# A change to a kernel

A Trainium2 kernel in Tile for eight cores. Each change is traced through the code before it is run; then its result is given, and at the end why.

## The inputs

From the reference program:

~~~python
kernel_name = 'mk_conv_preact_d1_conv_nchw384_r2_6287c4'
_drawn_inputs = setup_float32
def setup_float32(seed: int=0):
    np.random.seed(seed)
    _w = jnp.asarray
    def _rec_inputs():
        import jax
        import jax.numpy as jnp
        _gk = jax.random.key(0)
        x = -0.0001538 + 1 * jax.random.normal(jax.random.fold_in(_gk, 1), (16, 192, 32, 32), jnp.float32)
        return x
    x = _rec_inputs()
    def _L0_conv_setup():
        import jax, jax.numpy as jnp
        import numpy as np
        DIM = 192
        DIM_HEAD = 32
        NUM_HEAD = DIM // DIM_HEAD
        SCALE = DIM_HEAD ** (-0.5)
        key = jax.random.key(0)
        k1, k2, k3, k4 = jax.random.split(key, 4)
        x = jax.random.normal(k1, (16, DIM, 32, 32), dtype=jnp.float32)
        qkv_w = jax.random.normal(k2, (3 * DIM, DIM), dtype=jnp.float32) * DIM ** (-0.5)
        proj_w = jax.random.normal(k3, (DIM, DIM), dtype=jnp.float32) * DIM ** (-0.5)
        proj_b = jax.random.normal(k4, (DIM,), dtype=jnp.float32) * 0.01
        return {'x': x, 'qkv_w': qkv_w, 'proj_w': proj_w, 'proj_b': proj_b}
    _L0_conv_all = _L0_conv_setup()
    _L0_conv_in = {k: v for k, v in _L0_conv_all.items() if k in ('qkv_w', 'proj_w', 'proj_b')}
    del _L0_conv_all
    return {'x': x, 'L0_conv_qkv_w': _L0_conv_in['qkv_w'], 'L0_conv_proj_w': _L0_conv_in['proj_w'], 'L0_conv_proj_b': _L0_conv_in['proj_b']}
def setup_float32(seed=0):
    import zlib
    import numpy as np
    out = dict(_drawn_inputs(seed))
    spreads = {}
    factors = {'L0_conv_proj_b': 6.007}
    for name, (base, spread) in spreads.items():
        noise = np.random.default_rng([zlib.crc32(name.encode()), seed]).standard_normal(out[name].shape)
        drawn = base * np.exp(spread * noise) if base else spread * noise
        out[name] = jnp.asarray(drawn.astype(out[name].dtype))
    for name, factor in factors.items():
        out[name] = (out[name] * factor).astype(out[name].dtype)
    return out
def setup_inputs():
    return {k: jnp.asarray(v).astype(jnp.bfloat16) for k, v in setup_float32(0).items()}
~~~

## The kernel

This version passes the check below.

~~~python
import numpy as np
import ml_dtypes
from concourse import mybir
from concourse.libnrt import PhysicalAddress, get_dma_mask_from_physical, logical_to_physical_core_id
BF16 = mybir.dt.bfloat16
F32 = mybir.dt.float32
ACT = mybir.ActivationFunctionType
ALU = mybir.AluOpType
AX = mybir.AxisListType
ENG = mybir.EngineType
NB = 2
H = 96
N = 1024
QC = 256
KB = 8
NG = 8
LAG = 3
PAIRED = (3, 5)
UNPAIRED = (0, 1, 6, 7)
ND = 3 * (len(PAIRED) + len(UNPAIRED))
SCALE = 32 ** -0.5
EPS = 1e-5
def input_shard_spec():
    return {"x": (("core_a", "core_b", "hbm"), None, None, None)}
def _constants():
    bf = np.zeros((128, 128 + 96), np.float32)
    bf[:, 0:128] = np.eye(128)
    for j in range(3):
        bf[:, 128 + 42 * j:128 + 42 * j + (10, 10, 12)[j]] = 1.0
    g = np.zeros((128, 2 * 96 + 32), np.float32)
    for p in range(128):
        for c in range(192):
            if c // 6 == p // 4:
                g[p, c] = 1.0 / 6.0
    g[96:128, 192:224] = np.eye(32)
    return np.concatenate([bf.astype(ml_dtypes.bfloat16), g.view(ml_dtypes.bfloat16)], axis=1)
def kernel(tc, ins, outs):
    nc = tc.nc
    x, wqkv, wp, pb = (ins["x"], ins["L0_conv_qkv_w"], ins["L0_conv_proj_w"], ins["L0_conv_proj_b"])
    out = outs[0]
    cst_d = nc.inline_tensor(_constants(), name="cst")
    xv = x.rearrange("b (h p) a w -> b p h (a w)", h=2)
    outv = out.rearrange("(r b) (h p) a w -> b h p r (a w)", b=2, h=2)
    with (
        tc.sbuf_pool(name="const", bufs=1) as cp,
        tc.sbuf_pool(name="big", bufs=1) as bp,
        tc.sbuf_pool(name="work", bufs=2) as wk,
        tc.sbuf_pool(name="ptp", bufs=8) as ptp,
        tc.sbuf_pool(name="psp", bufs=4) as psp,
        tc.psum_pool(name="sps", bufs=2) as sps,
        tc.psum_pool(name="odps", bufs=1) as odps,
        tc.psum_pool(name="otps", bufs=1) as otps,
    ):
        recv = [bp.tile([H, 8, 512], BF16, name=f"recv{g}") for g in range(NG)]
        with tc.collective(
            replica_groups=[list(range(8))], shared_outs=[r[:] for r in recv], sems=NG
        ) as cc:
          with tc.manual_schedule():
            xt = [bp.tile([H, 2, N], BF16, name=f"x{b}") for b in range(NB)]
            wn = cp.tile([H, 6, 192], BF16, name="wn")
            wpn = cp.tile([H, 2, 192], BF16, name="wpn")
            cst = cp.tile([128, 224 + 448], BF16, name="cst_s")
            cbf = cst[:, 0:224]
            cg = cst[:, 224:672].bitcast(F32)
            pbt = cp.tile([H, 2], BF16, name="pbt")
            xs = [bp.tile([128, 1536], BF16, name=f"xs{b}") for b in range(NB)]
            epst = cp.tile([H, 1], F32, name="epst")
            nc.gpsimd.memset(epst[:], EPS)
            zero = cp.tile([128, 512], BF16, name="zero")
            nc.vector.memset(zero[:], 0.0)
            nc.scalar.preload_act_table_set("natural_log_exp_and_others")
            xsv = x.rearrange("b c a w -> b (c a w)").rearrange("b (p f) -> b p f", p=128)
            nc.sync.dma_start(out=xs[0][:], in_=xsv[0])
            nc.scalar.dma_start(out=cst[:], in_=cst_d[:, :])
            nc.sync.dma_start(out=wn[:].rearrange("p k c -> p (k c)"), in_=wqkv.rearrange("(p k) c -> p (k c)", p=H))
            nc.sync.dma_start(out=xt[0][:], in_=xv[0])
            nc.sync.dma_start(out=wpn[:].rearrange("p k c -> p (k c)"), in_=wp.rearrange("(p k) c -> p (k c)", p=H))
            nc.sync.dma_start(out=xs[1][:], in_=xsv[1])
            nc.sync.dma_start(out=xt[1][:], in_=xv[1])
            nc.sync.dma_start(out=pbt[:], in_=pb.rearrange("(k p) -> p k", p=H))
            ident = cbf[:H, 0:96]
            wt = cp.tile([H, 2, 576], BF16, name="wt")
            wpt = cp.tile([H, 2, 192], BF16, name="wpt")
            xn = [bp.tile([H, 2, N], BF16, name=f"xn{b}") for b in range(NB)]
            gstat = [bp.tile([128, 2, 2], F32, name=f"gs{b}") for b in range(NB)]
            bst = [bp.tile([128, 3, 6], F32, name=f"bst{b}") for b in range(NB)]
            def gn_stats(b, c):
                nc.vector.bn_stats(out=bst[b][:, c, :], in_=xs[b][:, c * 512:(c + 1) * 512])
            def gn_aggr(b, n):
                m = gstat[b][:, 0, :]
                nc.vector.bn_aggr(out=m, in_=bst[b][:, 0:n])
                nc.vector.scalar_tensor_tensor(out=m[:, 1:2], in0=m[:, 0:1], scalar=m[:, 0:1], in1=m[:, 1:2],
                                               op0=ALU.mult, op1=ALU.add)
            def gn_sums_act(b):
                junk = wk.tile([128, 2, 512], BF16, name="gnjunk", bufs=1)
                m = gstat[b][:, 1, :]
                nc.scalar.activation(out=junk[:, 0], in_=xs[b][:, 1024:1536], func=ACT.Copy, scale=1.0 / 1024, accum_out=m[:, 0:1])
                nc.scalar.activation(out=junk[:, 1], in_=xs[b][:, 1024:1536], func=ACT.Square, scale=1.0 / 32, accum_out=m[:, 1:2])
            def gn_coeffs(b):
                ps = otps.tile([H, 2, 2], F32, name="oth")
                n = 2 if b == 0 else 1
                for hh in range(2):
                    for k in range(n):
                        nc.tensor.matmul(out=ps[:, hh, :], lhsT=cg[:, hh * 96:hh * 96 + 96],
                                         rhs=gstat[b][:, k, :], start=k == 0, stop=k == n - 1)
                gm = wk.tile([H, 2, 2], F32, name="gm")
                nc.vector.tensor_scalar(out=gm[:], in0=ps[:], scalar1=3.0 / (n + 1), scalar2=None, op0=ALU.mult)
                var = wk.tile([H, 2], F32, name="gnvar")
                for hh in range(2):
                    nc.vector.scalar_tensor_tensor(out=var[:, hh:hh + 1], in0=gm[:, hh, 0:1], scalar=gm[:, hh, 0:1],
                                                   in1=gm[:, hh, 1:2], op0=ALU.mult, op1=ALU.subtract)
                rs = wk.tile([H, 2], F32, name="gnrs")
                nc.vector.tensor_scalar(out=var[:], in0=var[:], scalar1=-1.0, scalar2=0.0, op0=ALU.mult, op1=ALU.max)
                if b == 0:
                    lg = wk.tile([H, 2], F32, name="gnln")
                    nc.scalar.activation(out=lg[:], in_=var[:], func=ACT.Ln, bias=epst[:, 0:1])
                    nc.scalar.activation(out=rs[:], in_=lg[:], func=ACT.Exp, scale=-0.5)
                else:
                    half = wk.tile([H, 2], F32, name="gnhalf")
                    nc.gpsimd.memset(half[:], -0.5)
                    nc.gpsimd.tensor_scalar(out=var[:], in0=var[:], scalar1=EPS, scalar2=None, op0=ALU.add)
                    nc.gpsimd.tensor_tensor(out=rs[:], in0=var[:], in1=half[:], op=ALU.pow)
                nb = wk.tile([H, 2], F32, name="gnnb")
                nc.vector.scalar_tensor_tensor(out=nb[:], in0=gm[:, :, 0], scalar=-1.0, in1=rs[:], op0=ALU.mult, op1=ALU.mult)
                return rs, nb
            def gn_apply(eng, b, hh, rs, nb, c0, c1):
                eng.tensor_scalar(out=xn[b][:, hh, c0:c1], in0=xt[b][:, hh, c0:c1],
                                  scalar1=rs[:, hh:hh + 1], scalar2=nb[:, hh:hh + 1], op0=ALU.mult, op1=ALU.add)
            kt = [[bp.tile([H, 2, QC], BF16, name=f"kt{b}_{c}") for c in range(4)] for b in range(NB)]
            qt = [[bp.tile([H, 2, QC], BF16, name=f"qt{b}_{c}") for c in range(4)] for b in range(NB)]
            vt = [[bp.tile([128, 2, 192], BF16, name=f"vt{b}_{c}") for c in range(4)] for b in range(NB)]
            def qk_mm(ps, b, c, w0):
                for hh in range(2):
                    for ch in range(2):
                        nc.tensor.matmul(out=ps[:, hh * QC:(hh + 1) * QC],
                                         lhsT=wt[:, ch, w0 + hh * 96:w0 + hh * 96 + 96],
                                         rhs=xn[b][:, ch, c * QC:(c + 1) * QC], start=ch == 0, stop=ch == 1)
            def k_item(b, c):
                ps = otps.tile([H, 512], F32, name="oth")
                qk_mm(ps, b, c, 192)
                nc.vector.tensor_copy(out=kt[b][c][:].rearrange("p h q -> p (h q)"), in_=ps[:])
            def q_item(b, c):
                ps = otps.tile([H, 512], F32, name="oth")
                qk_mm(ps, b, c, 0)
                nc.vector.tensor_copy(out=qt[b][c][:].rearrange("p h q -> p (h q)"), in_=ps[:])
            def v_item(b, pr):
                ps = otps.tile([128, 2, 256], F32, name="oth")
                for k in range(2):
                    t0 = (pr * 2 + k) * 128
                    for ch in range(2):
                        nc.tensor.matmul(out=ps[:, k, 0:192], lhsT=xn[b][:, ch, t0:t0 + 128],
                                         rhs=wt[:, ch, 384:576], start=ch == 0, stop=ch == 1)
                nc.vector.tensor_copy(out=vt[b][pr][:], in_=ps[:, :, 0:192])
            def unit(u):
                return u // 32, (u // 8) % 4, u % 8
            s_tiles, p_tiles, ps_tiles, od_tiles, at_tiles = {}, {}, {}, {}, {}
            def qk(u):
                b, c, kb = unit(u)
                st = sps.tile([128, 3, 2, QC], F32, name="sps")
                s_tiles[u] = st
                for hh in range(2):
                    for j in range(3):
                        nc.tensor.matmul(out=st[:, j, hh, :],
                                         lhsT=kt[b][kb // 2][32 * j:32 * j + 32, hh, (kb % 2) * 128:(kb % 2) * 128 + 128],
                                         rhs=qt[b][c][32 * j:32 * j + 32, hh, :], start=True, stop=True)
            def expo(u):
                pt = ptp.tile([128, 3, 2, QC], BF16, name="pt")
                p_tiles[u] = pt
                nc.scalar.activation(out=pt[:].rearrange("p a b c -> p (a b c)"),
                                     in_=s_tiles[u][:].rearrange("p a b c -> p (a b c)"), func=ACT.Exp, scale=SCALE)
            def pair_add(u):
                t = psp.tile([128, 3, 512], BF16, name="psum2")
                ps_tiles[u] = t
                nc.vector.tensor_tensor(out=t[:].rearrange("p a b -> p (a b)"),
                                        in0=p_tiles[u - 1][:].rearrange("p a b c -> p (a b c)"),
                                        in1=p_tiles[u][:].rearrange("p a b c -> p (a b c)"), op=ALU.add)
            dq = []
            dcount = {}
            def av(u):
                b, c, kb = unit(u)
                g = u // 8
                if kb == 0:
                    od_tiles[g] = odps.tile([128, 512], F32, name="od")
                    dcount[g] = 0
                od = od_tiles[g]
                v = vt[b][kb // 2]
                def d_one():
                    if dq:
                        src, j = dq.pop(0)
                        nc.tensor.matmul(out=od[96:128, :], lhsT=cbf[:, 128 + 32 * j:160 + 32 * j], rhs=src(j),
                                         start=dcount[g] == 0, stop=dcount[g] == ND - 1, skip_group_check=True,
                                         tile_position=(0, 96))
                        dcount[g] += 1
                if kb in UNPAIRED:
                    dq.extend((lambda j: p_tiles[u][:, j].rearrange("p a b -> p (a b)"), j) for j in range(3))
                elif kb in PAIRED:
                    dq.extend((lambda j: ps_tiles[u][:, j, :], j) for j in range(3))
                for hh in range(2):
                    for j in range(3):
                        h = hh * 3 + j
                        nc.tensor.matmul(out=od[32 * j:32 * j + 32, hh * QC:(hh + 1) * QC],
                                         lhsT=v[:, kb % 2, 32 * h:32 * h + 32],
                                         rhs=p_tiles[u][:, j, hh, :], start=(kb == 0 and hh == 0),
                                         stop=(kb == 7), skip_group_check=True, tile_position=(0, 32 * j))
                    if hh == 0:
                        d_one()
                if len(dq) > (1 if kb in (2, 4) else 0):
                    d_one()
                if kb in (0, 1, 6) and len(dq) > 1:
                    d_one()
                while kb == 7 and dq:
                    d_one()
            ods_tiles, rt_tiles, rb_tiles = {}, {}, {}
            def od_copy(g):
                t = wk.tile([128, 512], F32, name="ods")
                ods_tiles[g] = t
                nc.vector.tensor_copy(out=t[:], in_=od_tiles[g][:])
            def recip(g):
                tp = otps.tile([128, 4, 32], F32, name="oth")
                for k in range(4):
                    nc.tensor.transpose(out=tp[:, k, :], in_=ods_tiles[g][96:128, k * 128:(k + 1) * 128],
                                        identity=cg[96:128, 192:224])
                rt = wk.tile([128, 4, 3], BF16, name="rt")
                with nc.allow_low_precision(reason="bf16 softmax denominators"):
                    nc.vector.reciprocal(out=rt[:], in_=tp[:, :, 0:30:10])
                re = wk.tile([128, 4, 3, 32], BF16, name="re")
                nc.vector.tensor_copy(out=re[:], in_=rt[:].unsqueeze(3).broadcast_to([128, 4, 3, 32]))
                rt_tiles[g] = re
            def norm(g):
                rb = otps.tile([H, 512], F32, name="oth")
                rt = rt_tiles[g]
                for k in range(4):
                    nc.tensor.matmul(out=rb[:, k * 128:(k + 1) * 128],
                                     lhsT=rt[:, k].rearrange("p a b -> p (a b)"),
                                     rhs=cbf[:, 0:128], start=True, stop=True)
                at = wk.tile([H, 2, QC], BF16, name="at", bufs=3)
                at_tiles[g] = at
                nc.vector.tensor_tensor(out=at[:].rearrange("p h q -> p (h q)"), in0=ods_tiles[g][0:96, :], in1=rb[:], op=ALU.mult)
            def proj(g):
                b, c = g // 4, g % 4
                ps = otps.tile([H, 2, QC], F32, name="oth")
                for oh in range(2):
                    for ih in range(2):
                        nc.tensor.matmul(out=ps[:, oh, :], lhsT=wpt[:, ih, oh * 96:oh * 96 + 96],
                                         rhs=at_tiles[g][:, ih, :], start=ih == 0, stop=ih == 1)
                y = bp.tile([H, 2, QC], BF16, name=f"y{g}")
                for oh in range(2):
                    nc.vector.scalar_tensor_tensor(out=y[:, oh, :], in0=ps[:, oh, :], scalar=pbt[:, oh:oh + 1],
                                                   in1=xt[b][:, oh, c * QC:(c + 1) * QC], op0=ALU.add, op1=ALU.add)
                return y
            def send(g, y):
                b, c = g // 4, g % 4
                yf = y[:].rearrange("p h q -> p (h q)")
                for arm in tc.SwitchCoreId([ENG.Pool, ENG.SP], n=128):
                    base = arm.logical - arm.logical % 8
                    r = arm.logical % 8
                    if r:
                        dst = PhysicalAddress.from_phys(logical_to_physical_core_id(base))
                        cc.remote_dma(recv[g][:, r, :], yf, remote_sem=cc.sems[g], pid=dst.pnc, routing_id=dst.rid,
                                      dma_engine_mask=get_dma_mask_from_physical(arm.pa.phys, dst.phys))
                    else:
                        inc = sum(get_dma_mask_from_physical(logical_to_physical_core_id(base + k), arm.pa.phys).bit_count()
                                  for k in range(1, 8))
                        if g == 0:
                            cc.wait_entry_barrier(synchronizes=[recv[0][:]])
                        for h in range(2):
                            nc.sync.dma_start(out=outv[b, h, :, 0, c * QC:(c + 1) * QC], in_=y[:, h, :])
                        cc.wait_inc(cc.sems[g], inc, acquire=[recv[g][:]])
                        rv = recv[g][:].rearrange("p r (h q) -> p r h q", h=2)
                        for h in range(2):
                            nc.sync.dma_start(out=outv[b, h, :, 1:8, c * QC:(c + 1) * QC], in_=rv[:, 1:8, h, :])
            def copy_w(eng, ch, c0, c1, tp):
                n = (c1 - c0) // 6
                eng(out=wt[:, ch, c0:c1].rearrange("c (p k) -> c p k", k=6),
                    in_=tp[:, ch, 0:576].rearrange("c (k p) -> c p k", k=6)[:, c0 // 6:c1 // 6, :])
            def warm(n):
                for _ in range(n):
                    nc.tensor.matmul(out=wps[:], lhsT=zero[:, 0:128], rhs=zero[:], start=True, stop=True)
            wps = odps.tile([128, 512], F32, name="od")
            warm(6)
            tp = sps.tile([H, 3, 1024], BF16, name="sps")
            gn_stats(0, 0)
            gn_sums_act(0)
            gn_stats(0, 1)
            gn_aggr(0, 2)
            for ch in range(2):
                for k in range(6):
                    nc.tensor.transpose(out=tp[:, ch, k * 96:(k + 1) * 96], in_=wn[:, k, ch * 96:(ch + 1) * 96],
                                        identity=ident)
                copy_w(nc.scalar.copy, ch, 0, 576, tp)
            warm(4)
            rs, nb = gn_coeffs(0)
            warm(4)
            gn_apply(nc.vector, 0, 0, rs, nb, 0, 256)
            nc.scalar.activation(out=xn[0][:, 1, 0:256], in_=xt[0][:, 1, 0:256], func=ACT.Identity, scale=rs[:, 1:2], bias=nb[:, 1:2])
            pk = [sps.tile([H, 512], F32, name="sps") for _ in range(2)]
            qk_mm(pk[0], 0, 0, 192)
            qk_mm(pk[1], 0, 0, 0)
            nc.scalar.copy(out=kt[0][0][:].rearrange("p h q -> p (h q)"), in_=pk[0][:])
            gn_apply(nc.vector, 0, 0, rs, nb, 256, 512)
            nc.vector.tensor_copy(out=qt[0][0][:].rearrange("p h q -> p (h q)"), in_=pk[1][:])
            gn_apply(nc.vector, 0, 1, rs, nb, 256, 512)
            for hh in range(2):
                gn_apply(nc.vector, 0, hh, rs, nb, 512, 1024)
            tp2 = otps.tile([H, 2, 192], BF16, name="oth")
            for k in range(2):
                for ch in range(2):
                    nc.tensor.transpose(out=tp2[:, ch, k * 96:(k + 1) * 96], in_=wpn[:, k, ch * 96:(ch + 1) * 96],
                                        identity=ident)
            for ch in range(2):
                nc.vector.tensor_copy(out=wpt[:, ch, :].rearrange("c (p k) -> c p k", k=2),
                                      in_=tp2[:, ch, :].rearrange("c (k p) -> c p k", k=2))
            items = {}
            def at_period(i, f, *a):
                items.setdefault(i, []).append((f, a))
            for i, it in enumerate([(k_item, 0, 1), (v_item, 0, 0), (k_item, 0, 2), (v_item, 0, 1), (k_item, 0, 3),
                                    (q_item, 0, 1), (v_item, 0, 2), (v_item, 0, 3)]):
                at_period(i, *it)
            at_period(9, q_item, 0, 2)
            at_period(10, q_item, 0, 3)
            for k, i in enumerate((6, 7, 8)):
                at_period(i, gn_stats, 1, k)
            at_period(9, gn_aggr, 1, 3)
            co = {}
            def coeffs1():
                co[1] = gn_coeffs(1)
            def apply1(hh):
                gn_apply(nc.gpsimd, 1, hh, co[1][0], co[1][1], 0, N)
            at_period(13, coeffs1)
            at_period(13, apply1, 0)
            at_period(13, apply1, 1)
            b1 = [(k_item, 1, c) for c in range(4)] + [(q_item, 1, c) for c in range(4)] + [(v_item, 1, c) for c in range(4)]
            for i, it in zip([15, 16, 17, 18, 22, 23, 24, 25, 26, 29, 30, 31], b1):
                at_period(i, *it)
            NU = NG * 8
            qk(0)
            for i in range(NU + LAG + 4):
                if i + 1 < NU:
                    qk(i + 1)
                if i < NU:
                    expo(i)
                    if i % 8 in PAIRED:
                        pair_add(i)
                ua = i - LAG
                if ua >= 8 and ua % 8 == 0:
                    recip(ua // 8 - 1)
                if 0 <= ua < NU:
                    av(ua)
                    if ua % 8 == 7:
                        od_copy(ua // 8)
                if ua >= 8 and ua % 8 == 0:
                    norm(ua // 8 - 1)
                if ua >= 9 and ua % 8 == 1:
                    g = ua // 8 - 1
                    send(g, proj(g))
                for f, a in items.pop(i, []):
                    f(*a)
~~~

## The check

Each version is built for the chip and then run in the instruction-level simulator with its race detector on. The run must end, and the outputs must be finite and agree with the reference within bounds. A version can fail by a data race, a semaphore race, a deadlock, NaN or inf, wrong values, a read of memory that it has not written, or a refusal by the build. The simulator fills memory that was never written with NaN and refuses most reads of bytes that still belong to an earlier tile. Tile gives a tile its slot at its first write; tiles of one tag take their slots in the order in which the code first writes them, while other ready work may be reordered; a deadlock over slots is found when the kernel is built.

## Change 1, to the kernel above

~~~diff
--- before.py
+++ after.py
@@ -15,9 +15,9 @@
 KB = 8
 NG = 8
 LAG = 3
-PAIRED = (3, 5)
-UNPAIRED = (0, 1, 6, 7)
-ND = 3 * (len(PAIRED) + len(UNPAIRED))
+PAIRED = ((1, 3, 5, 7),) * 4 + ((3, 5),) * 4
+UNPAIRED = tuple(tuple(k for k in range(8) if k not in p and k + 1 not in p) for p in PAIRED)
+ND = tuple(3 * (len(p) + len(u)) for p, u in zip(PAIRED, UNPAIRED))
 SCALE = 32 ** -0.5
 EPS = 1e-5
 def input_shard_spec():
@@ -97,14 +97,16 @@
                 nc.scalar.activation(out=junk[:, 0], in_=xs[b][:, 1024:1536], func=ACT.Copy, scale=1.0 / 1024, accum_out=m[:, 0:1])
                 nc.scalar.activation(out=junk[:, 1], in_=xs[b][:, 1024:1536], func=ACT.Square, scale=1.0 / 32, accum_out=m[:, 1:2])
             def gn_coeffs(b):
-                ps = otps.tile([H, 2, 2], F32, name="oth")
+                ps = otps.tile([H, 2, 2, 2], F32, name="oth")
                 n = 2 if b == 0 else 1
                 for hh in range(2):
-                    for k in range(n):
-                        nc.tensor.matmul(out=ps[:, hh, :], lhsT=cg[:, hh * 96:hh * 96 + 96],
-                                         rhs=gstat[b][:, k, :], start=k == 0, stop=k == n - 1)
+                    nc.tensor.matmul(out=ps[:, hh, 0:n, :].rearrange("p n k -> p (n k)"), lhsT=cg[:, hh * 96:hh * 96 + 96],
+                                     rhs=gstat[b][:, 0:n, :].rearrange("p n k -> p (n k)"), start=True, stop=True)
                 gm = wk.tile([H, 2, 2], F32, name="gm")
-                nc.vector.tensor_scalar(out=gm[:], in0=ps[:], scalar1=3.0 / (n + 1), scalar2=None, op0=ALU.mult)
+                if n == 2:
+                    nc.vector.tensor_reduce(out=gm[:], in_=ps[:].rearrange("p h n k -> p h k n"), axis=AX.X, op=ALU.add)
+                else:
+                    nc.vector.tensor_scalar(out=gm[:], in0=ps[:, :, 0, :], scalar1=1.5, scalar2=None, op0=ALU.mult)
                 var = wk.tile([H, 2], F32, name="gnvar")
                 for hh in range(2):
                     nc.vector.scalar_tensor_tensor(out=var[:, hh:hh + 1], in0=gm[:, hh, 0:1], scalar=gm[:, hh, 0:1],
@@ -188,26 +190,22 @@
                     if dq:
                         src, j = dq.pop(0)
                         nc.tensor.matmul(out=od[96:128, :], lhsT=cbf[:, 128 + 32 * j:160 + 32 * j], rhs=src(j),
-                                         start=dcount[g] == 0, stop=dcount[g] == ND - 1, skip_group_check=True,
+                                         start=dcount[g] == 0, stop=dcount[g] == ND[g] - 1, skip_group_check=True,
                                          tile_position=(0, 96))
                         dcount[g] += 1
-                if kb in UNPAIRED:
+                if kb in UNPAIRED[g]:
                     dq.extend((lambda j: p_tiles[u][:, j].rearrange("p a b -> p (a b)"), j) for j in range(3))
-                elif kb in PAIRED:
+                elif kb in PAIRED[g]:
                     dq.extend((lambda j: ps_tiles[u][:, j, :], j) for j in range(3))
                 for hh in range(2):
+                    if hh == 0 or len(dq) > 2:
+                        d_one()
                     for j in range(3):
                         h = hh * 3 + j
                         nc.tensor.matmul(out=od[32 * j:32 * j + 32, hh * QC:(hh + 1) * QC],
                                          lhsT=v[:, kb % 2, 32 * h:32 * h + 32],
                                          rhs=p_tiles[u][:, j, hh, :], start=(kb == 0 and hh == 0),
                                          stop=(kb == 7), skip_group_check=True, tile_position=(0, 32 * j))
-                    if hh == 0:
-                        d_one()
-                if len(dq) > (1 if kb in (2, 4) else 0):
-                    d_one()
-                if kb in (0, 1, 6) and len(dq) > 1:
-                    d_one()
                 while kb == 7 and dq:
                     d_one()
             ods_tiles, rt_tiles, rb_tiles = {}, {}, {}
@@ -277,7 +275,7 @@
                 for _ in range(n):
                     nc.tensor.matmul(out=wps[:], lhsT=zero[:, 0:128], rhs=zero[:], start=True, stop=True)
             wps = odps.tile([128, 512], F32, name="od")
-            warm(6)
+            warm(9)
             tp = sps.tile([H, 3, 1024], BF16, name="sps")
             gn_stats(0, 0)
             gn_sums_act(0)
@@ -287,10 +285,10 @@
                 for k in range(6):
                     nc.tensor.transpose(out=tp[:, ch, k * 96:(k + 1) * 96], in_=wn[:, k, ch * 96:(ch + 1) * 96],
                                         identity=ident)
-                copy_w(nc.scalar.copy, ch, 0, 576, tp)
-            warm(4)
+            for ch in range(2):
+                copy_w(nc.scalar.copy, ch, 0, 384, tp)
             rs, nb = gn_coeffs(0)
-            warm(4)
+            warm(7)
             gn_apply(nc.vector, 0, 0, rs, nb, 0, 256)
             nc.scalar.activation(out=xn[0][:, 1, 0:256], in_=xt[0][:, 1, 0:256], func=ACT.Identity, scale=rs[:, 1:2], bias=nb[:, 1:2])
             pk = [sps.tile([H, 512], F32, name="sps") for _ in range(2)]
@@ -302,6 +300,8 @@
             gn_apply(nc.vector, 0, 1, rs, nb, 256, 512)
             for hh in range(2):
                 gn_apply(nc.vector, 0, hh, rs, nb, 512, 1024)
+            for ch in range(2):
+                copy_w(nc.vector.tensor_copy, ch, 384, 576, tp)
             tp2 = otps.tile([H, 2, 192], BF16, name="oth")
             for k in range(2):
                 for ch in range(2):
@@ -313,45 +313,49 @@
             items = {}
             def at_period(i, f, *a):
                 items.setdefault(i, []).append((f, a))
-            for i, it in enumerate([(k_item, 0, 1), (v_item, 0, 0), (k_item, 0, 2), (v_item, 0, 1), (k_item, 0, 3),
-                                    (q_item, 0, 1), (v_item, 0, 2), (v_item, 0, 3)]):
+            for i, it in ((0, (k_item, 0, 1)), (1, (k_item, 0, 2)), (2, (v_item, 0, 0)), (3, (k_item, 0, 3)),
+                          (5, (v_item, 0, 1)), (6, (q_item, 0, 1)), (7, (v_item, 0, 2)), (9, (v_item, 0, 3)),
+                          (10, (q_item, 0, 2)), (15, (q_item, 0, 3))):
                 at_period(i, *it)
-            at_period(9, q_item, 0, 2)
-            at_period(10, q_item, 0, 3)
-            for k, i in enumerate((6, 7, 8)):
-                at_period(i, gn_stats, 1, k)
-            at_period(9, gn_aggr, 1, 3)
+            for k in range(3):
+                at_period(4 + k, gn_stats, 1, k)
+            at_period(7, gn_aggr, 1, 3)
             co = {}
             def coeffs1():
                 co[1] = gn_coeffs(1)
             def apply1(hh):
                 gn_apply(nc.gpsimd, 1, hh, co[1][0], co[1][1], 0, N)
-            at_period(13, coeffs1)
-            at_period(13, apply1, 0)
-            at_period(13, apply1, 1)
-            b1 = [(k_item, 1, c) for c in range(4)] + [(q_item, 1, c) for c in range(4)] + [(v_item, 1, c) for c in range(4)]
-            for i, it in zip([15, 16, 17, 18, 22, 23, 24, 25, 26, 29, 30, 31], b1):
+            at_period(8, coeffs1)
+            at_period(8, apply1, 0)
+            at_period(8, apply1, 1)
+            for i, it in ((16, (k_item, 1, 0)), (17, (q_item, 1, 0)), (18, (k_item, 1, 1)), (22, (k_item, 1, 2)),
+                          (23, (k_item, 1, 3)), (24, (v_item, 1, 0)), (25, (v_item, 1, 1)), (26, (q_item, 1, 1)),
+                          (30, (v_item, 1, 2)), (31, (v_item, 1, 3)), (33, (q_item, 1, 2)), (34, (q_item, 1, 3))):
                 at_period(i, *it)
             NU = NG * 8
+            avs = {i: [i - 4, i - 3] for i in range(4, NU - 1, 2)}
+            avs.update({NU - 1: [NU - 4], NU: [NU - 3, NU - 2], NU + 1: [NU - 1]})
             qk(0)
-            for i in range(NU + LAG + 4):
+            for i in range(NU + 2):
                 if i + 1 < NU:
                     qk(i + 1)
                 if i < NU:
                     expo(i)
-                    if i % 8 in PAIRED:
+                    if i % 8 in PAIRED[i // 8]:
                         pair_add(i)
-                ua = i - LAG
-                if ua >= 8 and ua % 8 == 0:
-                    recip(ua // 8 - 1)
-                if 0 <= ua < NU:
-                    av(ua)
-                    if ua % 8 == 7:
-                        od_copy(ua // 8)
-                if ua >= 8 and ua % 8 == 0:
-                    norm(ua // 8 - 1)
-                if ua >= 9 and ua % 8 == 1:
-                    g = ua // 8 - 1
+                if i < NU and i >= 8 and i % 8 == 3:
+                    recip(i // 8 - 1)
+                if i < NU and i >= 8 and i % 8 == 5:
+                    g = i // 8 - 1
                     send(g, proj(g))
+                for u in avs.get(i, []):
+                    av(u)
+                    if u % 8 == 7:
+                        od_copy(u // 8)
+                if i < NU and i >= 8 and i % 8 == 4:
+                    norm(i // 8 - 1)
                 for f, a in items.pop(i, []):
                     f(*a)
+            recip(NG - 1)
+            norm(NG - 1)
+            send(NG - 1, proj(NG - 1))
~~~

### Trace

1. Hunks in order.
   - `PAIRED`, `UNPAIRED` and `ND` become per-group tuples.
   - `gn_coeffs` takes a `[H,2,2,2]` PSUM tile of tag `oth`, one matmul per half, then a `tensor_reduce` or a scaling.
   - `av` moves its `d_one` calls and indexes the tuples by `g`.
   - The `warm` counts change: they touch `wps`, tag `od`.
   - The `tp` copies (tag `sps`) are split: ScalarE takes columns 0:384, and VectorE takes 384:576 later.
   - The item periods move.
   - `avs` replaces `LAG`; `recip`, `norm` and `send` get new periods and a tail after the loop.

2. Do the tuples agree? For p = (1,3,5,7), every k from 0 to 7 has k or k+1 in p, so `UNPAIRED` is empty and `ND` is 12. For p = (3,5), 2, 3, 4 and 5 drop out, leaving (0,1,6,7), and `ND` is 18. The groups number 4+4 = 8, and u // 8 runs 0..7.

3. Does each group pop exactly `ND` entries?
   - Groups 0-3: kb=0 finds `dq` empty. kb=1 pushes 3 and pops 1 (left 2; `len(dq) > 2` is false). kb=2 leaves 1. kb=3 goes to 4 and pops two (left 2). kb=4 leaves 1, kb=5 leaves 2, kb=6 leaves 1. kb=7 pushes to 4, pops two, and the `while` empties it. Total 12.
   - Groups 4-7: left 2, 3, 2, 3, 2, 3, 4; kb=7 starts from 7 and ends at zero. Total 18.

   The first pop has `dcount` 0, hence start, and it touches only partitions 96-127. The Trainium skill's PSUM page says a starting matmul clears bits per bank and written quadrant, so quadrants 0-2 keep their groups.

4. Is each `psum2` and `pt` slot free in time? `pair_add(9)` is the fifth `psum2` tile and needs tile 1 released. Its three entries are popped at kb=1, 2 and 3, that is in `av(1)` at i=4 and `av(2)`, `av(3)` at i=6. `expo(8)` needs `pt` 0, read by `av(0)` at i=4 and `pair_add(1)`. In group 4, kb=0's three entries are gone by kb=1, since kb=0 pops one and kb=1 pops two. The eight slots hold.

5. Does `avs` cover every unit? i=4 gives [0,1], i=6 gives [2,3], i=62 gives [58,59]; then 63:[60], 64:[61,62], 65:[63]. The loop ends at i = NU+1 = 65. `od_copy(0)` comes at i=10, `recip(0)` at 11, `norm(0)` after `av(8)`, `av(9)` at 12, `send(0)` at 13. `od_copy(6)` comes at 58 and `recip(6)` at 59. Group 7 is served after the loop. The single `od` slot passes from group 0 to group 1 at i=12, after the copy at 10.

6. Are the operands produced before use?
   - `kt[0][1..3]` are made at 0, 1, 3 and first read by `qk` at i = 1, 3, 5.
   - `vt[0][0..3]` are made at 2, 5, 7, 9 and read at 4, 6, 8, 10.
   - `qt[0][1..3]` are made at 6, 10, 15 and read at 7, 15, 23.
   - For image 1, `kt` and `qt` 0 come at 16-17 before i=31. `vt` ends at 31 before `av(32)` at 36. `qt[1][2]` at 33 precedes i=47, and `qt[1][3]` at 34 precedes i=55.
   - Statistics at 4, 5, 6, aggregation at 7 and coefficients at 8 are in order.

7. `gn_coeffs`: each half writes 4 columns for n=2, summed over n by `tensor_reduce` with `AX.X` on `p h k n` into `[H,2,2]`. The old scale was 3/3 = 1, so the value stands. For n=1 only `ps[:, :, 0, :]` is written and read, with scale 1.5 as before. The second half's start clears bits and not data, as the PSUM page states. VectorE may take one PSUM tensor input; it takes one here.

8. Column arithmetic of `copy_w`: 0:384 takes p 0..63 of 96, and 384:576 takes 64..95. Together they fill `wt`. The first reader of 384:576 is `v_item(0,0)` at i=2, written later in the code than the VectorE copies.

9. Who holds the `sps` slots while the split copies run? The pool has `bufs=2`, and the tag's first writers in code order are `tp` (transposes), `pk[0]`, `pk[1]`, then `qk(0)`. `tp` takes one slot and `pk[0]` the other. `pk[1]` is first written by `qk_mm(pk[1], 0, 0, 0)`. It needs a slot whose tile has finished: `tp` or `pk[0]`.

10. Can `pk[0]` give its slot to `pk[1]`? Its reader is `nc.scalar.copy(out=kt[0][0]...)`, which depends only on `pk[0]`, so `pk[0]` could be finished early. If slots are granted to any freed buffer, `pk[1]` can take `pk[0]`'s. That copy is written after `qk_mm(pk[1]...)` but on ScalarE, a different queue, and nothing before it there waits for `pk[1]`. A rotating grant would instead require `tp`'s slot. The language describes slots taken from a free pool, so both readings need following.

11. Rotating or `tp` reading: `tp` is finished only after `copy_w(nc.vector.tensor_copy, ch, 384, 576, tp)`. On VectorE the written order before it is `gn_apply(... 256, 512)`, `tensor_copy(out=qt[0][0]..., in_=pk[1][:])`, three more `gn_apply` calls, then `copy_w`. The `qt` copy waits for `pk[1]`'s matmuls, these wait for `tp`'s release, and the release waits for a VectorE instruction behind the `qt` copy. That is a closed circle if the VectorE order is kept, and `with tc.manual_schedule():` encloses it all.

12. Free-pool reading: `pk[1]` takes `pk[0]`'s slot and the VectorE chain runs, so `tp` is released. This escapes only if the grant in written order sees `pk[0]` as released. In the written order the `kt` copy follows `qk_mm(pk[1]...)`, so an allocator walking the code in order meets `pk[1]` with both slots still held. In the earlier code both `tp` copies stood before `pk`, so the slot was open at that point. No printed line shows how `manual_schedule` treats later ready work.

13. Other neighbours: the extra `warm` matmuls write only `wps`, finished before `od` 0. The tail's `oth` tiles are each used up before the next. `send(7)` keeps its semaphore counts.

14. Weighing: the arithmetic, the periods and the queue counts all close. What remains is `tp` held past `pk[1]` on a two-slot tag. With the written order kept, the third tile finds no free slot and the build should report a deadlock. Reordering of ready work by Tile would lift it, so a pass stays possible. The forecast is a deadlock over the `sps` slots.

Verdict before the run: it deadlocks (chance of passing: 30 in 100).

### Result

The version passed the check.

## Why change 1 passed

A near version was refused by the build:

~~~text
AssertionError: tensor_tensor: in0 and in1 cannot both be in PSUM; an instruction reads at most one non-scalar input from PSUM (copy one to SBUF first)
~~~

From that version to this one:

~~~diff
--- before.py
+++ after.py
@@ -105,5 +105,5 @@
                 gm = wk.tile([H, 2, 2], F32, name="gm")
                 if n == 2:
-                    nc.vector.tensor_tensor(out=gm[:], in0=ps[:, :, 0, :], in1=ps[:, :, 1, :], op=ALU.add)
+                    nc.vector.tensor_reduce(out=gm[:], in_=ps[:].rearrange("p h n k -> p h k n"), axis=AX.X, op=ALU.add)
                 else:
                     nc.vector.tensor_scalar(out=gm[:], in0=ps[:, :, 0, :], scalar1=1.5, scalar2=None, op0=ALU.mult)
~~~

The easiest break was the sum over the two partial statistics (the index `n`, each with two columns) in `gn_coeffs`. Its matmuls now leave both in one PSUM tile `ps`, to be added by VectorE.

The near version used `tensor_tensor` with `in0=ps[:, :, 0, :]` and `in1=ps[:, :, 1, :]`. The build refused it: "an instruction reads at most one non-scalar input from PSUM". The passing line gives one PSUM operand, `ps[:].rearrange("p h n k -> p h k n")`, to `tensor_reduce`, which sums the innermost `n`. The message decides this, and the Trainium skill's PSUM page agrees, adding that on trn2 a second PSUM input reads as zeros without an error. Run on a chip: not run.

The other place was tag `sps`, with two slots for `tp`, `pk[0]` and `pk[1]`. `tp` is now held until the VectorE `copy_w`, behind the copy of `pk[1]`. The third tile can still use the slot of `pk[0]`: its only reader is `nc.scalar.copy(out=kt[0][0]...)`, which does not depend on `pk[1]`. `qk(0)` can then take the slot of `pk[1]` after the `qt` copy. No circle is forced, and the build found none; which slot was actually given is not printed. The earlier kernel had both `tp` copies before `pk`.

The trace in hindsight. Step 12 went wrong. Its allocator "walking the code in order meets `pk[1]` with both slots still held" was assumed. The check prints that a tile gets its slot at its first write and that first writes of one tag keep code order, "while other ready work may be reordered". The ScalarE copy of `pk[0]` is such work, as step 10 had seen. Step 14 then ranked the assumption above the dependence.

Step 11's circle needs `pk[1]` to wait for `tp` in particular. Nothing printed ties it to that slot, so the circle follows from a rotating grant that no line states. Its VectorE chain is read correctly: the `qt` copy does stand before the late `copy_w`.

Step 7 closed the near version's fault correctly: one PSUM tensor input. The recount of steps 3 and 5 gives 12 and 18 pops and the same `avs` entries. No second fault was claimed.

To carry over. When a change holds a tile longer on a two-slot tag, look for any other tile of the tag whose last reader does not depend on the waiting one before calling it a deadlock. When partial results move into one PSUM tile, count the PSUM tensor inputs of the instruction that adds them.
